# A change to a kernel

A Trainium2 kernel in raw Bass. Each change is traced through the code before it is run; then its result is given, and at the end why.

## The inputs

From the reference program:

~~~python
kernel_name = 'mk_xattn_seq_d2_seqx_r8_ae75f2'
~~~

The reference program's inputs, by name, type and shape:

~~~text
x: float32 [4, 256, 256]
ctx_2048: float32 [4, 256, 256]
mask_1x1xSxS2_fc1: float32 [1, 1, 256, 256]
mask_Bx1xSxS2_ff1: float32 [4, 1, 256, 256]
L0_xattn_ln1_s: float32 [256]
L0_xattn_ln1_b: float32 [256]
L0_xattn_w_qkv: float32 [256, 768]
L0_xattn_b_qkv: float32 [768]
L0_xattn_w_ao: float32 [256, 256]
L0_xattn_b_ao: float32 [256]
L0_xattn_ln2_s: float32 [256]
L0_xattn_ln2_b: float32 [256]
L0_xattn_w_q: float32 [256, 256]
L0_xattn_b_q: float32 [256]
L0_xattn_w_kv: float32 [256, 512]
L0_xattn_b_kv: float32 [512]
L0_xattn_w_co: float32 [256, 256]
L0_xattn_b_co: float32 [256]
L0_xattn_ln3_s: float32 [256]
L0_xattn_ln3_b: float32 [256]
L0_xattn_w1: float32 [256, 1024]
L0_xattn_b1: float32 [1024]
L0_xattn_w2: float32 [1024, 256]
L0_xattn_b2: float32 [256]
L1_xattn_ln1_scale: float32 [256]
L1_xattn_ln1_offset: float32 [256]
L1_xattn_wq1: float32 [256, 2048]
L1_xattn_bq1: float32 [2048]
L1_xattn_wk1: float32 [256, 2048]
L1_xattn_bk1: float32 [2048]
L1_xattn_wv1: float32 [256, 2048]
L1_xattn_bv1: float32 [2048]
L1_xattn_wo1: float32 [2048, 256]
L1_xattn_bo1: float32 [256]
L1_xattn_bias_k1: float32 [1, 1, 16, 128]
L1_xattn_bias_v1: float32 [1, 1, 16, 128]
L1_xattn_ln2_scale: float32 [256]
L1_xattn_ln2_offset: float32 [256]
L1_xattn_wq2: float32 [256, 2048]
L1_xattn_bq2: float32 [2048]
L1_xattn_wk2: float32 [256, 2048]
L1_xattn_bk2: float32 [2048]
L1_xattn_wv2: float32 [256, 2048]
L1_xattn_bv2: float32 [2048]
L1_xattn_wo2: float32 [2048, 256]
L1_xattn_bo2: float32 [256]
L1_xattn_bias_k2: float32 [1, 1, 16, 128]
L1_xattn_bias_v2: float32 [1, 1, 16, 128]
L1_xattn_ln_mlp_scale: float32 [256]
L1_xattn_ln_mlp_offset: float32 [256]
L1_xattn_w_fc1: float32 [256, 1024]
L1_xattn_b_fc1: float32 [1024]
L1_xattn_w_fc2: float32 [1024, 256]
L1_xattn_b_fc2: float32 [256]
~~~

## The kernel

This version passes the check below. Parts that the changes do not touch are left out, as marked.

~~~python
from contextlib import ExitStack
import concourse.bass as bass
import concourse.mybir as mybir
P = 128
B, S, D = 4, 256, 256
TOK = B * S
NT = TOK // P
KD = D // P
QT = S // P
H0, HD0 = 16, 16
H1, HD1 = 16, 128
FF = 1024
NF = FF // P
CH = 512
PAIRS = H1 // 2
PH = 2
STEPS = 2 * B
EPS = 1e-5
MASKED = 10000.0
HG = P // HD0
TURN_LAG, PV_LAG = 3, 4
SP = S + 2
VEC = {}
# ... lines 24 to 30 left out
NVEC = _at
ROWS = ("b_ao", "b_co", "b2", "bo1", "bo2", "b_fc2")
def build(nc, x_in, enc_in, mask_self, mask_cross, consts, vec_in, row_in, w_qkv_in, w_ao_in, w_q_in, w_kv_in,
          w_co_in, w1_in, w2_in, wf1_in, wf2_in, wqk_in, wv_in, wo_in, vb_in, out):
    f32, f32r = mybir.dt.float32, mybir.dt.float32r
    ALU = mybir.AluOpType
    ACT = mybir.ActivationFunctionType
    AX = mybir.AxisListType
    ds = bass.ds
    with ExitStack() as ctx:
        def sb(name, shape, dt=f32):
            return in_turn.enter_context(nc.sbuf_tensor(name, shape, dt))
        def sem(name):
            return ctx.enter_context(nc.semaphore(name))
        in_turn = ctx
        x_acc = sb("x_acc", [P, NT, D])
        encT = sb("encT", [P, KD, TOK], f32)
        encTh = sb("encTh", [P, KD, TOK], f32r)
        encTl = sb("encTl", [P, KD, TOK], f32r)
        const = sb("const", [P, P + HG])
        ident = const[:, 0:P]
        head_rows = [const[:, P + j:P + j + 1] for j in range(HG)]
        vec = sb("vec", [P, NVEC])
        row = sb("row", [1, len(ROWS), D])
        ones = sb("ones", [1, P])
        neg_half = sb("neg_half", [P, NT])
        zeros = sb("zeros", [P, 1])
        stats = sb("stats", [P, NT, 6])
        mean_var = sb("mean_var", [P, NT, 2])
        var_eps = sb("var_eps", [P, NT])
        rstd = sb("rstd", [P, NT])
        xn = sb("xn", [P, NT, D])
        w_up = sb("w_up", [P, KD, FF])
        w_down = sb("w_down", [P, NF, D])
        hT = sb("hT", [P, KD, TOK])
        enc_tok = hT[:, :, :].rearrange("p k (h n) -> p (k h) n", n=D)
        raw_qk = [sb(f"raw_qk{i}", [P, 2, KD, HD1]) for i in range(2)]
        raw_v = sb("raw_v", [P, KD, 2 * HD1])
        raw_o = sb("raw_o", [P, 2, D])
        raw_vb = sb("raw_vb", [P, 2, 2 * HD1])
        bkh = sb("bkh", [P, PH * H1], f32r)
        bkl = sb("bkl", [P, PH * H1], f32r)
        in_turn = ExitStack()
        gelu_h = sb("gelu_h", [P, NF, CH], f32r)
        in_turn.close()
        in_turn = ctx
        ch = sb("ch", [P, 2, TOK], f32r)
        cl = sb("cl", [P, 2, TOK], f32r)
        first = ExitStack()
        in_turn = first
        w_qkv = sb("w_qkv", [P, KD, 3 * D])
        w_ao = sb("w_ao", [P, KD, D])
        w_q = sb("w_q", [P, KD, D])
        w_kv = sb("w_kv", [P, KD, 2 * D])
        w_co = sb("w_co", [P, KD, D])
        hb = sb("hb", [P, KD, S])
        encb = sb("encb", [P, KD, S])
        q0h, q0l = sb("q0h", [P, KD, S], f32r), sb("q0l", [P, KD, S], f32r)
        kxh, kxl = sb("kxh", [P, KD, S], f32r), sb("kxl", [P, KD, S], f32r)
        kph = [sb(f"kph{i}", [P, S], f32r) for i in range(4)]
        kpl = [sb(f"kpl{i}", [P, S], f32r) for i in range(4)]
        v0 = sb("v0", [P, QT, H0, HD0 + P])
        msk_next, msk, pen = sb("msk_next", [P, QT, S]), sb("msk", [P, QT, S]), sb("pen", [P, QT, S])
        tm = [sb(f"tm{i}", [P, QT, S]) for i in range(2)]
        um = [sb(f"um{i}", [P, QT, S]) for i in range(2)]
        umin = sb("umin", [P, 2, QT])
        p0 = [sb(f"p0_{i}", [P, QT, S]) for i in range(2)]
        psum0 = sb("psum0", [P, 4, QT])
        rsum0 = sb("rsum0", [P, 4, QT])
        pn0 = [sb(f"pn0_{i}", [P, QT, S]) for i in range(4)]
        pt0 = [sb(f"pt0_{i}", [P, QT, S]) for i in range(2)]
        ct0 = sb("ct0", [P, KD, S])
        first.close()
        in_turn = ctx
        hTh = sb("hTh", [P, KD, TOK], f32r)
        hTl = sb("hTl", [P, KD, TOK], f32r)
        in_turn = ExitStack()
        w_up_h, w_up_l = sb("w_up_h", [P, KD, FF], f32r), sb("w_up_l", [P, KD, FF], f32r)
        w_down_h, w_down_l = sb("w_down_h", [P, NF, D], f32r), sb("w_down_l", [P, NF, D], f32r)
        gelu_l = sb("gelu_l", [P, NF, CH], f32r)
        gelu = [sb(f"gelu{i}", [P, CH]) for i in range(2)]
        in_turn.close()
        in_turn = ctx
        qh = sb("qh", [P, 2, TOK], f32r)
        ql = sb("ql", [P, 2, TOK], f32r)
# ... lines 116 to 131 left out
        rs = sb("rs", [P, 4, QT])
        pn = [sb(f"pn{i}", [P, QT, S]) for i in range(2)]
        pth = [sb(f"pth{i}", [P, QT, S], f32r) for i in range(2)]
        ptl = [sb(f"ptl{i}", [P, QT, S], f32r) for i in range(2)]
        bank = [ctx.enter_context(nc.psum_tensor(f"bank{i}", [P, CH], f32)) for i in range(8)]
        d_wqkv = sem("d_wqkv")
        d_x0 = sem("d_x0")
        d_x, d_enc, d_const, d_vec, d_row = sem("d_x"), sem("d_enc"), sem("d_const"), sem("d_vec"), sem("d_row")
        d_m, d_w0, d_up = sem("d_m"), sem("d_w0"), sem("d_up")
        d_up2 = sem("d_up2")
        d_qk = [sem("d_qk0"), sem("d_qk1")]
        d_v, d_o, d_vb, d_out = sem("d_v"), sem("d_o"), sem("d_vb"), sem("d_out")
        init = sem("init")
        enc_mm, enc_ev = sem("enc_mm"), sem("enc_ev")
        enc_hi, enc_lo = sem("enc_hi"), sem("enc_lo")
        ln_st, ln_mv, ln_eps, ln_rstd, ln_xn = (sem(n) for n in ("ln_st", "ln_mv", "ln_eps", "ln_rstd", "ln_xn"))
        ln_mm, ln_ev = sem("ln_mm"), sem("ln_ev")
        h_hi, h_lo = sem("h_hi"), sem("h_lo")
        a_encb, a_mask = sem("a_encb"), sem("a_mask")
        a_qmm, a_qev, a_kmm, a_kev, a_vmm, a_vev = (sem(n) for n in ("a_qmm", "a_qev", "a_kmm", "a_kev", "a_vmm", "a_vev"))
        a_kp, a_s, a_t, a_u, a_p, a_rs, a_pn, a_tmm, a_tev, a_pv, a_cev = (sem(n) for n in (
            "a_kp", "a_s", "a_t", "a_u", "a_p", "a_rs", "a_pn", "a_tmm", "a_tev", "a_pv", "a_cev"))
        a_qhi, a_khi = sem("a_qhi"), sem("a_khi")
        a_zero = sem("a_zero")
        a_omm, a_x = sem("a_omm"), sem("a_x")
# ... lines 157 to 165 left out
        PAST = 4
        def start_counts(eng, *signals):
            for signal in signals:
                eng.sem_inc(signal, PAST)
        def col(name, i=0):
            return vec[:, ds(VEC[name] + i, 1)]
        HALF = NT // 2
        def ln_l0(a, b):
            return (a, 2 * a, QT, 2 * b, 0)
        def ln_half(k, half):
            return (2 * B + 2 * k + half, 4 * B + NT * k + HALF * half, HALF, HALF * half, HALF * half)
        def before(a, kind, b):
            return (0, B - 1) if isinstance(a, int) and a == B else (kind, b - 1)
        def group_is_key(i):
            return i % 2 == 0
        def group_head(i):
            return (i % 4) // 2
        def held(eng, reg, value):
            if isinstance(value, int):
                return value
            eng.reg_mov(reg, value)
            return reg
        def all_l0(attention):
            def loop(eng):
                attention(0, 0, 0, True, (0, 1))
                with eng.Fori(1, B - 1) as b:
                    attention(b, 0, b, False, (0, b + 1))
                attention(B - 1, 0, B - 1, False, (1, 0))
                attention(B, 1, 0, False, (1, 1))
                with eng.Fori(1, B - 1) as b:
                    attention(b + B, 1, b, False, (1, b + 1))
                attention(2 * B - 1, 1, B - 1, False, None)
            return loop
        def weight_part(i):
            if i < NF // 2:
                at = slice(i * 2 * P, (i + 1) * 2 * P)
                return tuple(w[:, :, at] for w in (w_up, w_up_h, w_up_l))
            at = slice(2 * i - NF, 2 * i - NF + 2)
            return tuple(w[:, at, :] for w in (w_down, w_down_h, w_down_l))
        block = ctx.enter_context(nc.Block())
        @block.sync
        def _(sp):
            count_reg = sp.alloc_register()
            x_tiles = x_in.rearrange("(t p) d -> p t d", p=P)
            sp.dma_start(x_acc[:, 0:QT, :], x_tiles[:, 0:QT, :]).then_inc(d_x0, 16)
            sp.dma_start(const[:, :], consts).then_inc(d_const, 16)
            sp.dma_start(vec[:, :], vec_in).then_inc(d_vec, 16)
            sp.dma_start(w_qkv[:, :, :], w_qkv_in.rearrange("(k p) n -> p k n", p=P)).then_inc(d_wqkv, 16)
            sp.dma_start(msk_next[:, :, :], mask_self.rearrange("(t p) k -> p t k", p=P)).then_inc(d_m, 16)
            sp.dma_start(row[:, :, :], row_in).then_inc(d_row, 16)
            sp.dma_start(x_acc[:, QT:NT, :], x_tiles[:, QT:NT, :]).then_inc(d_x, 16)
            sp.dma_start(enc_tok, enc_in.rearrange("(t p) d -> p t d", p=P)).then_inc(d_enc, 16)
            for wt, src in ((w_ao, w_ao_in), (w_q, w_q_in), (w_kv, w_kv_in), (w_co, w_co_in)):
                sp.dma_start(wt[:, :, :], src.rearrange("(k p) n -> p k n", p=P)).then_inc(d_w0, 16)
            sp.dma_start(w_up[:, :, :], w1_in.rearrange("(k p) n -> p k n", p=P)).then_inc(d_up, 16)
            sp.dma_start(w_down[:, :, :], w2_in.rearrange("(k p) n -> p k n", p=P)).then_inc(d_up, 16)
            def load_pair(n, first):
                for i in range(2):
                    if not first:
                        sp.wait_ge(w_qk, n * 4 + 2 * i - 2)
                    sp.dma_start(raw_qk[i][:, :, :, :], wqk_in[ds(n * 2 + i, 1)].rearrange(
                        "a p (c k m) -> p (a c) k m", c=2, k=KD)).then_inc(d_qk[i], 16)
                    if i == 0:
# ... lines 229 to 234 left out
                        sp.dma_start(raw_vb[:, :, :], vb_in[ds(n, 1)].rearrange(
                            "a (c m) -> a c m", c=2).to_broadcast([P, 2, 2 * HD1])).then_inc(d_vb, 16)
                if not first:
                    sp.wait_ge(w_o, n * 2)
# ... lines 239 to 260 left out
        def _(pool):
            count_reg = pool.alloc_register()
            other_reg = pool.alloc_register()
            start_counts(pool, v_lo)
            pool.memset(ones[:, :], 1.0).then_inc(init, 1)
            pool.memset(neg_half[:, :], -0.5).then_inc(init, 1)
            pool.memset(zeros[:, :], 0.0).then_inc(init, 1)
            pool.wait_ge(init, 3)
            pool.wait_ge(d_vec, 16)
            pool.tensor_scalar(bkh[:, :], vec[:, VEC["bias_k"]:VEC["bias_k"] + PH * H1], 1.0, 1.0,
                               ALU.mult, ALU.mult).then_inc(init, 1)
            pool.wait_ge(init, 4)
            pool.tensor_tensor(bkl[:, :], vec[:, VEC["bias_k"]:VEC["bias_k"] + PH * H1], bkh[:, :],
                               ALU.subtract).then_inc(init, 1)
            def layer_norm(call):
                c, t0, n, _, at = call
                count = held(pool, count_reg, t0 + n)
                pool.wait_ge(init, 3)
                pool.wait_ge(ln_mv, count)
                pool.tensor_scalar(var_eps[:, at:at + n], mean_var[:, at:at + n, 1], 1.0, EPS, ALU.mult,
                                   ALU.add).then_inc(ln_eps, 1)
                pool.wait_ge(ln_eps, c + 1)
                pool.tensor_tensor(rstd[:, at:at + n], var_eps[:, at:at + n], neg_half[:, 0:n], ALU.pow).then_inc(ln_rstd, 1)
            pool.wait_ge(d_const, 16)
            def key_rows(g, h, unit):
                if h % HG == 0:
                    count = held(pool, count_reg, unit + 1)
                else:
                    count = None
                if isinstance(g, int) and g < 4:
                    used = None
                else:
                    used = held(pool, other_reg, g - 3)
                pool.wait_ge(init, 3)
                if count is not None:
                    pool.wait_ge(a_kev, count)
                if used is not None:
                    pool.wait_ge(a_s, used)
                for dst, src in ((kph, kxh), (kpl, kxl)):
                    pool.tensor_scalar(dst[h % 4][:, :], src[:, h // HG, :], head_rows[h % HG],
                                       -float(HD0) ** -0.5, ALU.mult, ALU.mult).then_inc(a_kp, 1)
            def normalise(g, h):
                count = held(pool, count_reg, g + 1)
                turned = None if isinstance(g, int) and g < 4 else held(pool, other_reg, g - 3)
                pool.wait_ge(init, 3)
                pool.wait_ge(a_rs, count)
                if turned is not None:
                    pool.wait_ge(a_tmm, turned)
                for t in range(QT):
                    pool.tensor_scalar(pn0[h % 4][:, t, :], p0[h % 2][:, t, :], rsum0[:, h % 4, t:t + 1], 1.0,
                                       ALU.mult, ALU.mult).then_inc(a_pn, 1)
            def attention0(a, kind, b, first, next):
                g = a * H0
                if first:
                    layer_norm(ln_l0(0, 0))
                    key_rows(0, 0, 0)
                    key_rows(1, 1, 0)
                for s in range(H0):
                    if s + 2 < H0:
                        key_rows(g + s + 2, s + 2, a * 2 + (s + 2) // HG)
                    elif next is not None:
                        key_rows(g + s + 2, s + 2 - H0, a * 2 + 2)
                    if s >= 1:
                        normalise(g + s - 1, s - 1)
                    elif not first:
                        normalise(g - 1, H0 - 1)
                    if s == 5 and next is not None:
                        layer_norm(ln_l0(a + 1, 0))
                        if next[0] == 1:
                            pool.wait_ge(enc_ev, NT)
                            pool.wait_ge(a_vmm, a * 2 + 2)
                            pool.tensor_copy(encb[:, :, :], encT[:, :, ds(next[1] * S, S)]).then_inc(a_encb, 1)
                    if s == 5 and next is None:
                        layer_norm(ln_half(0, 0))
                if next is None:
                    normalise(g + H0 - 1, H0 - 1)
            all_l0(attention0)(pool)
            def mlp_weights_lo(m, parts):
                for i in parts:
                    raw, hi, lo = weight_part(i)
                    pool.wait_ge(m_whi, NF * m + i + 1)
                    pool.tensor_tensor(lo, raw, hi, ALU.subtract).then_inc(m_wlo, 1)
            mlp_weights_lo(0, range(NF // 2))
            layer_norm(ln_half(0, 1))
            mlp_weights_lo(0, range(NF // 2, NF))
            pool.wait_ge(enc_hi, 1)
            pool.tensor_tensor(encTl[:, :, :], encT[:, :, :], encTh[:, :, :], ALU.subtract).then_inc(enc_lo, 1)
            layer_norm(ln_half(1, 0))
            def split_lo(lo, raw, hi, s):
                pool.tensor_tensor(lo, raw, hi, ALU.subtract).then_inc(s, 1)
            def qk_lo(n, i):
                pool.wait_ge(w_qk, n * 4 + 2 * i + 1)
                split_lo(wqk_l[i][:, :, :, :], raw_qk[i][:, :, :, :], wqk_h[i][:, :, :, :], w_qk)
            def v_lo_(n):
                pool.wait_ge(w_v, n * 2 + 1)
                split_lo(wv_l[:, :, :], raw_v[:, :, :], wv_h[:, :, :], w_v)
            def v_bias_(n):
                pool.wait_ge(d_vb, n * 16 + 16)
                pool.wait_ge(v_t, PAST + n * 4)
                split_lo(v_bias[:, :], raw_vb[:, 0, :], raw_vb[:, 1, :], w_vb)
            def o_lo_(n):
                pool.wait_ge(w_o, n * 2 + 1)
                split_lo(wo_l[:, :, :], raw_o[:, :, :], wo_h[:, :, :], w_o)
            def key_bias(n, c, scores_done):
                count = held(pool, count_reg, PAST + scores_done)
                pool.wait_ge(init, 3)
                pool.wait_ge(s_mm, count)
                for dst, src in ((kh, bkh), (kl, bkl)):
                    pool.tensor_copy(dst[:, :, 2 * c:2 * c + 2, S:SP], src[:, ds(n * 2, 2)].unsqueeze(
                        2).unsqueeze(3).to_broadcast([P, 2, 2, 2])).then_inc(kb, 1)
            def norm(g, s):
                count = held(pool, count_reg, g + 1)
                turned = held(pool, other_reg, PAST + g - 1)
                pool.wait_ge(init, 3)
                pool.wait_ge(t_mm, turned)
                pool.wait_ge(s_rs, count)
                for t in range(QT):
                    pool.tensor_scalar(pn[s % 2][:, t, :], pr[s % 4][:, t, 0:S], rs[:, s % 4, t:t + 1], 1.0,
                                       ALU.mult, ALU.mult).then_inc(s_pn, 1)
            def value_lo(n, j):
                pool.wait_ge(v_hi, n * 4 + j + 1)
                pool.tensor_tensor(vl[:, 2 * j:2 * j + 2, :], vt[j % 2][:, :, :], vh[:, 2 * j:2 * j + 2, :],
                                   ALU.subtract).then_inc(v_lo, 1)
            def pair(n, first, last):
                for s in range(STEPS):
# ... lines 386 to 425 left out
                pair(n0 + (PAIRS - 1), False, True)
                layer_norm(ln_half(ph + 2, 0))
            mlp_weights_lo(1, range(NF // 2))
            layer_norm(ln_half(PH + 1, 1))
            mlp_weights_lo(1, range(NF // 2, NF))
        @block.scalar
        def _(act):
            count_reg = act.alloc_register()
            start_counts(act, s_exp)
            act.wait_ge(init, 3)
            act.activation(v0[:, :, :, HD0:HD0 + P], zeros[:, 0:1].unsqueeze(2).unsqueeze(3).to_broadcast(
                [P, QT, H0, P]), ACT.Copy).then_inc(a_zero, 1)
            act.wait_ge(d_vec, 16)
            def ln_out(call, dst, banks, scale, offset):
                _, t0, n, _, at = call
                for j in range(n // 2):
                    count = held(act, count_reg, t0 // 2 + j + 1)
                    act.wait_ge(d_vec, 16)
                    act.wait_ge(ln_mm, count)
                    for k in range(KD):
                        act.activation(dst[:, k, (at + 2 * j) * P:(at + 2 * j + 2) * P],
                                       bank[banks[j]][:, k * S:(k + 1) * S],
                                       ACT.Identity, bias=offset(k), scale=scale(k)).then_inc(ln_ev, 1)
                    if dst is hT:
                        act.wait_ge(ln_ev, t0 + 2 * j + 2)
                        tokens = slice((at + 2 * j) * P, (at + 2 * j + 2) * P)
                        act.activation(hTh[:, :, tokens], hT[:, :, tokens], ACT.Copy).then_inc(h_hi, 1)
            def queries(unit, kind):
                u, m = unit
                act.wait_ge(a_qmm, u + 1)
                act.activation(q0h[:, m, :], bank[7 - m][:, 0:S], ACT.Identity,
                               bias=col(("bq_s", "bq_c")[kind], m), scale=1.0).then_inc(a_qhi, 1)
            def keys(unit, kind):
                u, m = unit
                act.wait_ge(a_kmm, u + 1)
                act.activation(kxh[:, m, :], bank[6 + m][:, 0:S], ACT.Identity,
                               bias=col(("bk_s", "bk_c")[kind], m), scale=1.0).then_inc(a_khi, 1)
            def vals(unit):
                u, m = unit
                act.wait_ge(a_vmm, u + 1)
                for t in range(QT):
                    act.activation(v0[:, t, m * HG:(m + 1) * HG, 0:HD0], bank[7 - m][:, t * P:(t + 1) * P].rearrange(
                        "p (h d) -> p h d", h=HG), ACT.Copy).then_inc(a_vev, 1)
            def context(unit, kind):
                u, m = unit
                act.wait_ge(a_pv, u * HG + HG)
                act.activation(ct0[:, m, :], bank[4 + m][:, 0:S], ACT.Identity,
                               bias=col(("bv_s", "bv_c")[kind], m), scale=1.0).then_inc(a_cev, 1)
            def attention0(a, kind, b, first, next):
                g = a * H0
                def normed(a, kind):
                    names = (("ln1_s", "ln1_b"), ("ln2_s", "ln2_b"))[kind]
                    ln_out(ln_l0(a, 0), hb, (6,), lambda k: col(names[0], k), lambda k: col(names[1], k))
                def pt(g, h):
                    act.wait_ge(a_tmm, g + 1)
                    if not (isinstance(g, int) and g < 2):
                        act.wait_ge(a_pv, g - 1)
                    act.activation(pt0[h % 2][:, :, :], bank[2 + h % 2][:, :], ACT.Copy).then_inc(a_tev, 1)
                if first:
                    normed(0, 0)
                    queries((0, 0), 0)
                    keys((0, 0), 0)
                    vals((0, 0))
                for s in range(H0):
                    if s >= TURN_LAG or not first:
                        pt(g + s - TURN_LAG, (s - TURN_LAG) % H0)
                    act.wait_ge(a_u, (g + s) * 2 + 2)
                    if not (isinstance(g, int) and g + s < 2):
                        act.wait_ge(a_pn, (g + s) * 2 - 2)
                    for t in range(QT):
                        act.activation(p0[s % 2][:, t, :], um[s % 2][:, t, :], ACT.Exp, bias=umin[:, s % 2, t:t + 1],
                                       scale=-1.0, accum_out=psum0[:, s % 4, t:t + 1]).then_inc(a_p, 1)
                    if first and s < NT // 2:
                        act.wait_ge(enc_mm, s + 1)
                        for k in range(KD):
                            act.activation(encT[:, k, 2 * s * P:(2 * s + 2) * P], bank[5][:, k * S:(k + 1) * S],
                                           ACT.Copy).then_inc(enc_ev, 1)
                    if s == 1:
                        queries((a * 2 + 1, 1), kind)
                    if s == 2:
                        keys((a * 2 + 1, 1), kind)
                    if s == 4:
                        vals((a * 2 + 1, 1))
                        if not first:
                            context((a * 2 - 1, 1), before(a, kind, b)[0])
                    if s == 7 and next is not None:
                        normed(a + 1, next[0])
                    if s == 9 and next is not None:
                        queries((a * 2 + 2, 0), next[0])
                    if s == 10 and next is not None:
                        keys((a * 2 + 2, 0), next[0])
                    if s == 12:
                        context((a * 2, 0), kind)
                        if next is not None:
                            vals((a * 2 + 2, 0))
                if next is None:
                    for s in range(TURN_LAG):
                        pt(g + H0 + s - TURN_LAG, H0 + s - TURN_LAG)
                    context((a * 2 + 1, 1), kind)
            all_l0(attention0)(act)
            def mlp(call, m, func, scale, offset, bias):
                for i in range(NF):
                    if i == NF // 2:
                        ln_out(ln_half(call, 0), hT, (6, 7), scale, offset)
                    raw, hi, _ = weight_part(i)
                    act.activation(hi, raw, ACT.Copy).then_inc(m_whi, 1)
                for c in range(TOK // CH):
                    if c == 1:
# ... lines 534 to 549 left out
            def proj_hi(n, i, turn=None, bk=6):
                grp, head = n * 8 + (i if turn is None else turn), n * 2 + group_head(i)
                hh, c = group_head(i), i // 4
                count = held(act, count_reg, PAST + grp + 1)
                act.wait_ge(d_vec, 16)
                act.wait_ge(g_mm, count)
                if group_is_key(i):
                    act.activation(kh[:, hh, 2 * c:2 * c + 2, 0:S], bank[bk][:, :].rearrange(
                        "p (b s) -> p b s", b=2), ACT.Identity, bias=col("bk", head), scale=1.0).then_inc(g_hi, 1)
                else:
                    act.activation(qh[:, hh, c * CH:(c + 1) * CH], bank[bk][:, :], ACT.Identity,
                                   bias=col("bq", head), scale=1.0).then_inc(g_hi, 1)
            def split_hi(hi, raw, loaded, count, s):
                act.wait_ge(loaded, count)
                act.activation(hi, raw, ACT.Copy).then_inc(s, 1)
            def v_weights(n):
                act.wait_ge(v_mm, PAST + n * 4)
                split_hi(wv_h[:, :, :], raw_v[:, :, :], d_v, n * 16 + 16, w_v)
            def o_weights(n):
                act.wait_ge(o_mm, PAST + n * 4)
                split_hi(wo_h[:, :, :], raw_o[:, :, :], d_o, n * 16 + 16, w_o)
            def qk_weights(n, i, groups_done):
                act.wait_ge(g_mm, PAST + groups_done)
                split_hi(wqk_h[i][:, :, :, :], raw_qk[i][:, :, :, :], d_qk[i], n * 16 + 16, w_qk)
            def value_hi(n, j):
                act.wait_ge(v_t, PAST + n * 4 + j + 1)
                act.activation(vh[:, 2 * j:2 * j + 2, :], vt[j % 2][:, :, :], ACT.Copy).then_inc(v_hi, 1)
            def pt_hi(g, s):
                act.wait_ge(t_mm, PAST + g + 1)
                act.activation(pth[s % 2][:, :, :], bank[4][:, :], ACT.Copy).then_inc(t_hi, 1)
            def ctx_hi(g, s, n):
                hh, b = s % 2, s // 2
                count = held(act, count_reg, PAST + g + 1)
                act.wait_ge(d_vec, 16)
                act.wait_ge(pv_mm, count)
                act.activation(ch[:, hh, b * S:(b + 1) * S], bank[5][:, 0:S], ACT.Identity,
                               bias=col("bias_v", n * 2 + hh), scale=1.0).then_inc(c_hi, 1)
            def exps(g, s):
                act.wait_ge(s_nm, g + 1)
                for t in range(QT):
                    act.activation(pr[s % 4][:, t, :], bank[2 * (s % 2) + t][:, 0:S + 1], ACT.Exp,
                                   bias=nm[:, s % 4, t:t + 1], scale=float(HD1) ** -0.5,
                                   accum_out=sums[:, s % 4, t:t + 1]).then_inc(s_exp, 1)
            def normed_half(ph, half):
                call = ln_half(ph + 1, half)
                ln_out(call, hT, ((2, 3), (7, 5))[half], lambda k: col("lnx_s", ph * 2 + k),
                       lambda k: col("lnx_b", ph * 2 + k))
# ... lines 597 to 659 left out
        def _(dve):
# ... lines 661 to 663 left out
            def ln_stats(call):
                c, t0, n, x0, at = call
                for t in range(n):
                    dve.bn_stats(stats[:, at + t, :], x_acc[:, ds(x0 + t, 1), :].rearrange(
                        "p a d -> p (a d)")).then_inc(ln_st, 1)
                for t in range(n):
                    count = held(dve, count_reg, t0 + t + 1)
                    dve.wait_ge(d_x0, 16)
                    dve.wait_ge(ln_st, count)
                    dve.bn_aggr(mean_var[:, at + t, :], stats[:, at + t, :]).then_inc(ln_mv, 1)
            def ln_rows(call):
                c, t0, n, x0, at = call
                dve.wait_ge(ln_rstd, c + 1)
                if not (isinstance(c, int) and c == 0):
                    dve.wait_ge(ln_mm, t0 // 2 if n == QT or (isinstance(c, int) and c == 2 * B) else
                                (t0 - HALF) // 2)
                for t in range(n):
                    dve.tensor_scalar(xn[:, at + t, :], x_acc[:, ds(x0 + t, 1), :].rearrange("p a d -> p (a d)"),
                                      mean_var[:, at + t, 0:1], rstd[:, at + t:at + t + 1], ALU.subtract,
                                      ALU.mult).then_inc(ln_xn, 1)
            def layer_norm(call):
                ln_stats(call)
                ln_rows(call)
            def queries(unit, kind):
                u, m = unit
                dve.wait_ge(a_qhi, u + 1)
                dve.scalar_tensor_tensor(out=q0l[:, m, :], in0=bank[7 - m][:, 0:S], scalar=col(("bq_s", "bq_c")[kind], m),
                                         in1=q0h[:, m, :], op0=ALU.add, op1=ALU.subtract).then_inc(a_qev, 1)
            def keys(unit, kind):
                u, m = unit
                dve.wait_ge(a_khi, u + 1)
                dve.scalar_tensor_tensor(out=kxl[:, m, :], in0=bank[6 + m][:, 0:S], scalar=col(("bk_s", "bk_c")[kind], m),
                                         in1=kxh[:, m, :], op0=ALU.add, op1=ALU.subtract).then_inc(a_kev, 1)
            def take_mask(i, a):
                if i > 0:
                    loaded = held(dve, count_reg, i * 16 + 16)
                    used = held(dve, other_reg, a * (2 * H0))
                    dve.wait_ge(d_x, 16)
                    dve.wait_ge(a_u, used)
                    dve.wait_ge(d_m, loaded)
                else:
                    dve.wait_ge(d_m, 16)
                dve.tensor_copy(msk[:, :, :], msk_next[:, :, :]).then_inc(a_mask, 1)
                dve.tensor_scalar(pen[:, :, :], msk_next[:, :, :], -MASKED, MASKED, ALU.mult,
                                  ALU.add).then_inc(a_mask, 1)
                dve.wait_ge(a_mask, i * 2 + 2)
            def add_out0(a, b):
                dve.wait_ge(a_omm, a + 1)
                xs = x_acc[:, ds(b * QT, QT), :]
                dve.tensor_tensor(xs, xs, bank[7][:, :].rearrange("p (t d) -> p t d", t=QT), ALU.add).then_inc(a_x, 1)
            def row_sums(g, h):
                dve.wait_ge(a_p, g * 2 + 2)
                dve.reciprocal(rsum0[:, h % 4, :], psum0[:, h % 4, :]).then_inc(a_rs, 1)
            def attention0(a, kind, b, first, next):
                if first:
                    layer_norm(ln_l0(0, 0))
                    queries((0, 0), 0)
                    keys((0, 0), 0)
                    take_mask(0, 0)
                elif kind == 1:
                    take_mask(b + 1, a)
                for s in range(H0):
                    g = a * H0 + s
                    if s == 2:
                        queries((a * 2 + 1, 1), kind)
                    if s == 3:
                        keys((a * 2 + 1, 1), kind)
                    if s == 10 and next is not None:
                        queries((a * 2 + 2, 0), next[0])
                    if s == 11 and next is not None:
                        keys((a * 2 + 2, 0), next[0])
                    dve.wait_ge(a_s, g + 1)
                    dve.tensor_tensor(tm[s % 2][:, :, :].rearrange("p t k -> p (t k)"), bank[s % 2][:, :],
                                      msk[:, :, :].rearrange("p t k -> p (t k)"), ALU.mult).then_inc(a_t, 1)
                    count = held(dve, count_reg, g + 1)
                    used = None if isinstance(g, int) and g < 2 else held(dve, other_reg, g * 2 - 2)
                    dve.wait_ge(a_mask, 2)
                    if used is not None:
                        dve.wait_ge(a_p, used)
                    dve.wait_ge(a_t, count)
                    for t in range(QT):
                        dve.tensor_tensor_reduce(um[s % 2][:, t, :], tm[s % 2][:, t, :], pen[:, t, :], 1.0,
                                                 3.0e38, ALU.add, ALU.min, umin[:, s % 2, t:t + 1]).then_inc(a_u, 1)
                    if s >= 1 or not first:
                        row_sums(g - 1, (s - 1) % H0)
                    if s == 4 and first:
                        dve.wait_ge(d_x, 16)
                    if s == 4 and next is not None:
                        if next[0] == 1:
                            count = held(dve, count_reg, a - 2)
                            dve.wait_ge(d_x, 16)
                            dve.wait_ge(a_x, count)
                        ln_stats(ln_l0(a + 1, next[1]))
                    if s == 6 and next is not None:
                        ln_rows(ln_l0(a + 1, next[1]))
                    if s == 4 and next is None:
                        dve.wait_ge(a_x, a - 1)
                        ln_stats(ln_half(0, 0))
                    if s == 6 and next is None:
                        ln_rows(ln_half(0, 0))
                    if s == 7 and not first:
                        add_out0(a - 1, before(a, kind, b)[1])
                if next is None:
                    row_sums(a * H0 + H0 - 1, H0 - 1)
                    add_out0(a, b)
                    dve.wait_ge(a_x, a + 1)
# ... lines 770 to 773 left out
            def hT_lo(call, half):
                for j in range(2):
                    dve.wait_ge(h_hi, 4 * call + 2 * half + j + 1)
                    at = slice((2 * half + j) * S, (2 * half + j + 1) * S)
                    dve.tensor_tensor(hTl[:, :, at], hT[:, :, at], hTh[:, :, at], ALU.subtract).then_inc(h_lo, 1)
            def mlp(call, m):
                ln_stats(ln_half(call, 1))
# ... lines 781 to 783 left out
                for c in range(TOK // CH):
                    for f in range(NF):
# ... lines 786 to 791 left out
                        dve.tensor_tensor(gelu_l[:, f, :], gelu[f % 2][:, :], gelu_h[:, f, :],
                                          ALU.subtract).then_inc(m_glo, 1)
                    if c == 0:
                        hT_lo(call, 1)
                    for j in range(2):
# ... lines 797 to 799 left out
                        dve.tensor_tensor(xs, xs, bank[4 + j][:, :].rearrange("p (t d) -> p t d", t=2),
                                          ALU.add).then_inc(m_x, 1)
                    if c == 0 and m == 0:
                        dve.wait_ge(m_x, 2)
# ... lines 804 to 806 left out
            def proj_lo(n, i, turn=None, bk=6):
                head, hh, c = n * 2 + group_head(i), group_head(i), i // 4
                dve.wait_ge(g_hi, n * 8 + (i if turn is None else turn) + 1)
                if group_is_key(i):
                    dve.scalar_tensor_tensor(out=kl[:, hh, 2 * c:2 * c + 2, 0:S],
                                             in0=bank[bk][:, :].rearrange("p (b s) -> p b s", b=2),
                                             scalar=col("bk", head), in1=kh[:, hh, 2 * c:2 * c + 2, 0:S],
                                             op0=ALU.add, op1=ALU.subtract).then_inc(g_lo, 1)
                else:
                    dve.scalar_tensor_tensor(out=ql[:, hh, c * CH:(c + 1) * CH], in0=bank[bk][:, :],
                                             scalar=col("bq", head), in1=qh[:, hh, c * CH:(c + 1) * CH],
                                             op0=ALU.add, op1=ALU.subtract).then_inc(g_lo, 1)
            def pt_lo(g, s):
                dve.wait_ge(t_hi, g + 1)
                dve.tensor_tensor(ptl[s % 2][:, :, :].rearrange("p t k -> p (t k)"), bank[4][:, :],
                                  pth[s % 2][:, :, :].rearrange("p t k -> p (t k)"), ALU.subtract).then_inc(t_lo, 1)
            def ctx_lo(g, s, n):
                hh, b = s % 2, s // 2
                dve.wait_ge(c_hi, g + 1)
                dve.scalar_tensor_tensor(out=cl[:, hh, b * S:(b + 1) * S], in0=bank[5][:, 0:S],
                                         scalar=col("bias_v", n * 2 + hh), in1=ch[:, hh, b * S:(b + 1) * S],
                                         op0=ALU.add, op1=ALU.subtract).then_inc(c_lo, 1)
            def row_max(g, s):
                dve.wait_ge(s_mm, PAST + g + 1)
                for t in range(QT):
                    dve.tensor_reduce(mx[:, s % 4, t:t + 1], bank[2 * (s % 2) + t][:, 0:S + 1], AX.X,
                                      ALU.max).then_inc(s_max, 1)
                dve.wait_ge(s_max, g * 2 + 2)
                dve.tensor_scalar(nm[:, s % 4, :], mx[:, s % 4, :], -float(HD1) ** -0.5, None,
                                  ALU.mult).then_inc(s_nm, 1)
            def row_recip(g, s):
                dve.wait_ge(s_exp, PAST + g * 2 + 2)
                dve.reciprocal(rs[:, s % 4, :], sums[:, s % 4, :]).then_inc(s_rs, 1)
            def values(n, j):
                dve.wait_ge(w_vb, n + 1)
                dve.wait_ge(v_lo, PAST + n * 4 + j - 1)
                dve.wait_ge(v_mm, PAST + n * 4 + j + 1)
                dve.tensor_tensor(vt[j % 2][:, :, :], bank[7][:, :].rearrange("p (t m) -> p t m", t=2),
                                  v_bias[:, :].unsqueeze(1).to_broadcast([P, 2, 2 * HD1]), ALU.add).then_inc(v_t, 1)
            def add_out(n, j):
                dve.wait_ge(o_mm, PAST + n * 4 + j + 1)
                xs = x_acc[:, 2 * j:2 * j + 2, :]
                dve.tensor_tensor(xs, xs, bank[7][:, :].rearrange("p (t d) -> p t d", t=2),
                                  ALU.add).then_inc(o_x, 1)
            def pair(n, first, last, ph=None):
                for s in range(STEPS):
# ... lines 853 to 913 left out
        def _(pe):
# ... lines 915 to 917 left out
            pe.wait_ge(d_const, 16)
            def mm3(dst, lh, ll, rh, rl, start, stop):
                pe.matmul(dst, lh, rh, start=start, stop=False)
                pe.matmul(dst, ll, rh, start=False, stop=False)
                return pe.matmul(dst, lh, rl, start=False, stop=stop)
            def transposes(src, j, bk, signal):
                for k in range(KD):
                    for t in range(2):
                        last = pe.transpose(bank[bk][:, k * S + t * P:k * S + (t + 1) * P],
                                            src[:, 2 * j + t, k * P:(k + 1) * P], ident)
                last.then_inc(signal, 1)
            def layer_norm(call, banks):
                _, t0, n, _, at = call
                for j in range(n // 2):
                    pe.wait_ge(ln_xn, t0 + 2 * j + 2)
                    transposes(xn, at // 2 + j, banks[j], ln_mm)
            def mm_bias(dst, r, first=True):
                pe.matmul(dst, ones[0:1, :], row[0:1, ds(r, 1), :].rearrange("p a d -> p (a d)"),
                          start=first, stop=False)
            def source(kind):
                return ((w_qkv, D, 2 * D, hb), (w_kv, 0, D, encb))[kind]
            def queries(unit, kind):
                u, m = unit
                wq = (w_qkv, w_q)[kind]
                for k in range(KD):
                    last = pe.matmul(bank[7 - m][:, 0:S], wq[:, k, m * P:(m + 1) * P], hb[:, k, :],
                                     start=(k == 0), stop=(k == KD - 1))
                last.then_inc(a_qmm, 1)
            def keys(unit, kind):
                u, m = unit
                w, koff, _, src = source(kind)
                for k in range(KD):
                    last = pe.matmul(bank[6 + m][:, 0:S], w[:, k, koff + m * P:koff + (m + 1) * P], src[:, k, :],
                                     start=(k == 0), stop=(k == KD - 1))
                last.then_inc(a_kmm, 1)
            def vals(unit, kind):
                u, m = unit
                w, _, voff, src = source(kind)
                for t in range(QT):
                    for k in range(KD):
                        last = pe.matmul(bank[7 - m][:, t * P:(t + 1) * P], src[:, k, t * P:(t + 1) * P],
                                         w[:, k, voff + m * P:voff + (m + 1) * P], start=(k == 0), stop=(k == KD - 1))
                last.then_inc(a_vmm, 1)
            def scores0(a, s):
                g = a * H0 + s
                if s % HG == 0:
                    pe.wait_ge(a_qev, a * 2 + s // HG + 1)
                pe.wait_ge(a_kp, g * 2 + 2)
                if not (isinstance(g, int) and g < 2):
                    pe.wait_ge(a_t, g - 1)
                for t in range(QT):
                    last = mm3(bank[s % 2][:, t * S:(t + 1) * S], q0h[:, s // HG, t * P:(t + 1) * P],
                               q0l[:, s // HG, t * P:(t + 1) * P], kph[s % 4][:, :], kpl[s % 4][:, :], True, True)
                last.then_inc(a_s, 1)
            def turn0(g, h):
                pe.wait_ge(a_pn, g * 2 + 2)
                if not (isinstance(g, int) and g < 2):
                    pe.wait_ge(a_tev, g - 1)
                for kt in range(QT):
                    for t in range(QT):
                        last = pe.transpose(bank[2 + h % 2][:, kt * S + t * P:kt * S + (t + 1) * P],
                                            pn0[h % 4][:, t, kt * P:(kt + 1) * P], ident)
                last.then_inc(a_tmm, 1)
            def pv0(a, h):
                g, m, j = a * H0 + h, h // HG, h % HG
                if j == 0:
                    pe.wait_ge(a_vev, a * 4 + 2 * m + 2)
                    if not (isinstance(a, int) and a == 0):
                        pe.wait_ge(a_cev, a * 2 + m - 1)
                pe.wait_ge(a_tev, g + 1)
                at = h * (HD0 + P) - j * HD0
                for kt in range(QT):
                    last = pe.matmul(bank[4 + m][:, 0:S],
                                     v0[:, kt, :, :].rearrange("p h d -> p (h d)")[:, at:at + P],
                                     pt0[h % 2][:, kt, :], start=(j == 0 and kt == 0),
                                     stop=(j == HG - 1 and kt == QT - 1))
                last.then_inc(a_pv, 1)
            def out0(a, kind, t):
                if t == 0:
                    pe.wait_ge(a_cev, a * 2 + 2)
                    if not (isinstance(a, int) and a == 0):
                        pe.wait_ge(a_x, a)
                mm_bias(bank[7][:, t * D:(t + 1) * D], kind)
                for k in range(KD):
                    last = pe.matmul(bank[7][:, t * D:(t + 1) * D], ct0[:, k, t * P:(t + 1) * P],
                                     (w_ao, w_co)[kind][:, k, :], start=False, stop=(k == KD - 1))
                if t == QT - 1:
                    last.then_inc(a_omm, 1)
            def attention0(a, kind, b, first, next):
                if first:
                    layer_norm(ln_l0(0, 0), (6,))
                    pe.wait_ge(ln_ev, 2)
                    pe.wait_ge(d_wqkv, 16)
                    queries((0, 0), 0)
                    keys((0, 0), 0)
                    pe.wait_ge(a_qev, 1)
                    vals((0, 0), 0)
                for s in range(H0):
                    if isinstance(a, int) and a == 0 and s == 4:
                        pe.wait_ge(d_w0, 4 * 16)
                    scores0(a, s)
                    if s >= TURN_LAG:
                        turn0(a * H0 + s - TURN_LAG, s - TURN_LAG)
                    elif not first:
                        turn0(a * H0 + s - TURN_LAG, s - TURN_LAG + H0)
                    if s >= PV_LAG:
                        pv0(a, s - PV_LAG)
                    elif not first:
                        pv0(a - 1, s - PV_LAG + H0)
                    if first and s < NT // 2:
                        if s == 0:
                            pe.wait_ge(d_enc, 16)
                        else:
# ... lines 1031 to 1055 left out
                                pe.wait_ge(a_encb, a - (B - 2))
                            keys((a * 2 + 2, 0), next[0])
                        if s == 12:
                            pe.wait_ge(a_qev, a * 2 + 3)
                            vals((a * 2 + 2, 0), next[0])
                if next is None:
                    for s in range(H0, H0 + PV_LAG):
                        if s - TURN_LAG < H0:
                            turn0(a * H0 + s - TURN_LAG, s - TURN_LAG)
                        pv0(a, s - PV_LAG)
                    for t in range(QT):
                        out0(a, kind, t)
            pe.wait_ge(d_row, 16)
            pe.wait_ge(init, 3)
            pe.wait_ge(a_zero, 1)
            all_l0(attention0)(pe)
            def mlp(call, m, bias_row):
                layer_norm(ln_half(call, 0), (6, 7))
                for c in range(TOK // CH):
                    pe.wait_ge(h_lo, 4 * call + 2 * c + 2)
                    for f in range(NF):
                        n = (2 * m + c) * NF + f
                        if c > 0 or f >= 4:
                            pe.wait_ge(m_gelu, n - 3)
                        if c == 0 and f % 2 == 0:
# ... lines 1081 to 1105 left out
            def proj(n, i, bk=6):
                hh, c, w = group_head(i), i // 4, int(group_is_key(i))
                src_h, src_l = ((hTh, hTl), (encTh, encTl))[w]
                for k in range(KD):
                    last = mm3(bank[bk][:, :], wqk_h[hh][:, w, k, :], wqk_l[hh][:, w, k, :],
                               src_h[:, k, c * CH:(c + 1) * CH], src_l[:, k, c * CH:(c + 1) * CH],
                               k == 0, k == KD - 1)
                last.then_inc(g_mm, 1)
            def scores(g, s):
                hh, b = s % 2, s // 2
                pe.wait_ge(s_exp, PAST + g * 2 - 2)
                for t in range(QT):
                    at = b * S + t * P
                    last = mm3(bank[2 * (s % 2) + t][:, 0:SP], qh[:, hh, at:at + P], ql[:, hh, at:at + P],
                               kh[:, hh, b, :], kl[:, hh, b, :], True, True)
                last.then_inc(s_mm, 1)
            def turn(g, s):
                pe.wait_ge(t_lo, PAST + g)
                pe.wait_ge(s_pn, g * 2 + 2)
                for kt in range(QT):
                    for t in range(QT):
                        last = pe.transpose(bank[4][:, kt * S + t * P:kt * S + (t + 1) * P],
                                            pn[s % 2][:, t, kt * P:(kt + 1) * P], ident)
                last.then_inc(t_mm, 1)
            def pv(g, s, n):
                hh, b = s % 2, s // 2
                pe.wait_ge(t_lo, PAST + g + 1)
                if hh == 0:
                    pe.wait_ge(v_lo, PAST + n * 4 + b + 1)
                pe.wait_ge(c_lo, PAST + g)
                for kt in range(QT):
                    last = mm3(bank[5][:, 0:S], vh[:, 2 * b + kt, hh * P:(hh + 1) * P],
                               vl[:, 2 * b + kt, hh * P:(hh + 1) * P], pth[s % 2][:, kt, :], ptl[s % 2][:, kt, :],
                               kt == 0, kt == QT - 1)
                last.then_inc(pv_mm, 1)
            def values(n, j, free, count):
                pe.wait_ge(free, PAST + count)
                for t in range(2):
                    at = (2 * j + t) * P
                    for k in range(KD):
                        last = mm3(bank[7][:, t * S:(t + 1) * S], encTh[:, k, at:at + P],
                                   encTl[:, k, at:at + P], wv_h[:, k, :], wv_l[:, k, :], k == 0, k == KD - 1)
                last.then_inc(v_mm, 1)
            def attn_out(n, j, free, count, bias_row=None):
                context = held(pe, count_reg, PAST + n * STEPS + 2 * j + 2)
                out = held(pe, other_reg, PAST + count)
                pe.wait_ge(d_row, 16)
                pe.wait_ge(free, out)
                pe.wait_ge(c_lo, context)
# ... lines 1155 to 1254 left out
def kernel(**inputs):
# ... lines 1256 to 1262 left out
    def cols(v):
        return v.reshape(-1, P).T
# ... lines 1265 to 1277 left out
    row = _np.stack([L0["b_ao"], L0["b_co"], L0["b2"], L1["bo1"], L1["bo2"], L1["b_fc2"]])[None]
    rows_of = _np.arange(P)[:, None] // HD0 == _np.arange(HG)[None]
    consts = _np.concatenate([_np.eye(P), rows_of], axis=1).astype(_np.float32)
    def heads(w):
        return w.reshape(KD, P, H1, HD1).transpose(2, 1, 0, 3)
# ... lines 1283 to 1300 left out
    for name, v in feeds.items():
        v = _np.ascontiguousarray(v)
        arrays[f"in_{name}"] = v
        args.append(nc.dram_tensor(f"in_{name}", v.shape, _mybir.dt.from_np(v.dtype), kind="ExternalInput").ap())
    out = nc.dram_tensor("out_x", (TOK, D), _mybir.dt.float32, kind="ExternalOutput").ap()
# ... lines 1306 to 1309 left out
~~~

## The check

Each version is built for the chip and then run in the instruction-level simulator with its race detector on. The run must end, and the outputs must be finite and agree with the reference within bounds. A version can fail by a data race, a semaphore race, a deadlock, NaN or inf, wrong values, a read of memory that it has not written, or a refusal by the build. The simulator fills memory that was never written with NaN and refuses most reads of bytes that still belong to an earlier tile.

## Change 1, to the kernel above

~~~diff
--- before.py
+++ after.py
@@ -51,8 +51,9 @@
         ident = const[:, 0:P]
         head_rows = [const[:, P + j:P + j + 1] for j in range(HG)]
         vec = sb("vec", [P, NVEC])
-        row = sb("row", [1, len(ROWS), D])
-        ones = sb("ones", [1, P])
+        row_hi_lo = sb("row_hi_lo", [2, len(ROWS), D], f32r)
+        ones = sb("ones", [2, P])
+        ones_r = sb("ones_r", [2, P], f32r)
         neg_half = sb("neg_half", [P, NT])
         zeros = sb("zeros", [P, 1])
         stats = sb("stats", [P, NT, 6])
@@ -72,6 +73,10 @@
         bkl = sb("bkl", [P, PH * H1], f32r)
         in_turn = ExitStack()
         gelu_h = sb("gelu_h", [P, NF, CH], f32r)
+        in_turn.close()
+        in_turn = ExitStack()
+        row = sb("row", [2, len(ROWS), D])
+        row_h = sb("row_h", [2, len(ROWS), D], f32r)
         in_turn.close()
         in_turn = ctx
         ch = sb("ch", [P, 2, TOK], f32r)
@@ -100,6 +105,7 @@
         pn0 = [sb(f"pn0_{i}", [P, QT, S]) for i in range(4)]
         pt0 = [sb(f"pt0_{i}", [P, QT, S]) for i in range(2)]
         ct0 = sb("ct0", [P, KD, S])
+        row_top = sb("row_top", [2, len(ROWS), D])
         first.close()
         in_turn = ctx
         hTh = sb("hTh", [P, KD, TOK], f32r)
@@ -141,6 +147,7 @@
         d_up2 = sem("d_up2")
         d_qk = [sem("d_qk0"), sem("d_qk1")]
         d_v, d_o, d_vb, d_out = sem("d_v"), sem("d_o"), sem("d_vb"), sem("d_out")
+        b_ones, b_hi, b_lo, b_top, b_rows = (sem(n) for n in ("b_ones", "b_hi", "b_lo", "b_top", "b_rows"))
         init = sem("init")
         enc_mm, enc_ev = sem("enc_mm"), sem("enc_ev")
         enc_hi, enc_lo = sem("enc_hi"), sem("enc_lo")
@@ -210,9 +217,9 @@
             sp.dma_start(x_acc[:, 0:QT, :], x_tiles[:, 0:QT, :]).then_inc(d_x0, 16)
             sp.dma_start(const[:, :], consts).then_inc(d_const, 16)
             sp.dma_start(vec[:, :], vec_in).then_inc(d_vec, 16)
+            sp.dma_start(row[:, :, :], row_in.to_broadcast([2, len(ROWS), D])).then_inc(d_row, 16)
             sp.dma_start(w_qkv[:, :, :], w_qkv_in.rearrange("(k p) n -> p k n", p=P)).then_inc(d_wqkv, 16)
             sp.dma_start(msk_next[:, :, :], mask_self.rearrange("(t p) k -> p t k", p=P)).then_inc(d_m, 16)
-            sp.dma_start(row[:, :, :], row_in).then_inc(d_row, 16)
             sp.dma_start(x_acc[:, QT:NT, :], x_tiles[:, QT:NT, :]).then_inc(d_x, 16)
             sp.dma_start(enc_tok, enc_in.rearrange("(t p) d -> p t d", p=P)).then_inc(d_enc, 16)
             for wt, src in ((w_ao, w_ao_in), (w_q, w_q_in), (w_kv, w_kv_in), (w_co, w_co_in)):
@@ -313,6 +320,9 @@
                 g = a * H0
                 if first:
                     layer_norm(ln_l0(0, 0))
+                    pool.wait_ge(b_hi, 1)
+                    pool.tensor_scalar(row_top[:, :, :], row_h[:, :, :], ident[0:2, 0:1], 1.0, ALU.mult,
+                                       ALU.mult).then_inc(b_top, 1)
                     key_rows(0, 0, 0)
                     key_rows(1, 1, 0)
                 for s in range(H0):
@@ -435,6 +445,9 @@
             act.wait_ge(init, 3)
             act.activation(v0[:, :, :, HD0:HD0 + P], zeros[:, 0:1].unsqueeze(2).unsqueeze(3).to_broadcast(
                 [P, QT, H0, P]), ACT.Copy).then_inc(a_zero, 1)
+            act.activation(ones_r[:, :], ones[:, :], ACT.Copy).then_inc(b_ones, 1)
+            act.wait_ge(d_row, 16)
+            act.activation(row_h[:, :, :], row[:, :, :], ACT.Copy).then_inc(b_hi, 1)
             act.wait_ge(d_vec, 16)
             def ln_out(call, dst, banks, scale, offset):
                 _, t0, n, _, at = call
@@ -717,6 +730,12 @@
             def attention0(a, kind, b, first, next):
                 if first:
                     layer_norm(ln_l0(0, 0))
+                    dve.wait_ge(b_hi, 1)
+                    dve.tensor_tensor(row[:, :, :], row[:, :, :], row_h[:, :, :], ALU.subtract).then_inc(b_lo, 1)
+                    dve.wait_ge(b_lo, 1)
+                    dve.wait_ge(b_top, 1)
+                    dve.scalar_tensor_tensor(out=row_hi_lo[:, :, :], in0=row[:, :, :], scalar=ident[0:2, 1:2],
+                                             in1=row_top[:, :, :], op0=ALU.mult, op1=ALU.add).then_inc(b_rows, 1)
                     queries((0, 0), 0)
                     keys((0, 0), 0)
                     take_mask(0, 0)
@@ -932,7 +951,7 @@
                     pe.wait_ge(ln_xn, t0 + 2 * j + 2)
                     transposes(xn, at // 2 + j, banks[j], ln_mm)
             def mm_bias(dst, r, first=True):
-                pe.matmul(dst, ones[0:1, :], row[0:1, ds(r, 1), :].rearrange("p a d -> p (a d)"),
+                pe.matmul(dst, ones_r[:, :], row_hi_lo[:, ds(r, 1), :].rearrange("p a d -> p (a d)"),
                           start=first, stop=False)
             def source(kind):
                 return ((w_qkv, D, 2 * D, hb), (w_kv, 0, D, encb))[kind]
@@ -1015,6 +1034,8 @@
                 for s in range(H0):
                     if isinstance(a, int) and a == 0 and s == 4:
                         pe.wait_ge(d_w0, 4 * 16)
+                        pe.wait_ge(b_ones, 1)
+                        pe.wait_ge(b_rows, 1)
                     scores0(a, s)
                     if s >= TURN_LAG:
                         turn0(a * H0 + s - TURN_LAG, s - TURN_LAG)
@@ -1065,7 +1086,6 @@
                         pv0(a, s - PV_LAG)
                     for t in range(QT):
                         out0(a, kind, t)
-            pe.wait_ge(d_row, 16)
             pe.wait_ge(init, 3)
             pe.wait_ge(a_zero, 1)
             all_l0(attention0)(pe)
~~~

### Trace

1. Hunks in order.
 - `row` leaves the persistent area. `row_hi_lo` [2, 6, 256] f32r takes its place, `ones` becomes [2, 128], and `ones_r` [2, 128] f32r is new.
 - `row` and `row_h` [2, 6, 256] go into a temporary stack after `gelu_h` closes, which itself closes before `ch`.
 - `row_top` joins the `first` stack after `ct0`.
 - Semaphores `b_ones`, `b_hi`, `b_lo`, `b_top`, `b_rows` are added.
 - The row DMA broadcasts to 2 partitions and is issued earlier.
 - Pool writes `row_top`. Act writes `ones_r` and `row_h`. DVE rewrites `row` in place and writes `row_hi_lo`.
 - `mm_bias` takes `ones_r` and `row_hi_lo`.
 - PE waits on `b_ones` and `b_rows` at s == 4 of a == 0, and PE's early `d_row` wait goes.

2. Layout. `row` is 6·256·4 = 6144 B per partition, and so is `row_h`, 12288 B together. `gelu_h` is 8·512·4 = 16384 B. `ch` plus `cl` is 2·8192 = 16384 B, at the same start. So `row` and `row_h` lie under `gelu_h`, `ch` and `cl`, not under `w_qkv`, which starts after `cl`. `row_top` follows `ct0`, so no live tile of `first` shares it.

3. Space. Persistent growth is `ones_r`, 512 B; `row_hi_lo` replaces 6144 B by 6144 B, and `ones` still costs 512 B. The `first` tiles add up to 16384 (weights) + 4096 + 4096 + 4096 + 8192 (`hb` to `kpl`) + 18432 (`v0`) + 6144 + 8192 + 80 + 4096 + 8192 + 4096 + 2048 = 88144 B, then 94288 B with `row_top`. The common part is near 84500 B plus 16384 B for `ch` and `cl`, so the `first` phase stands near 195000 B, against about 208 KiB. The later attention phase has left-out tiles, so its total cannot be formed; it grows by 512 B only.

4. DMA operand. `row_in` is [1, 6, 256] by `_np.stack([...])[None]`, and `to_broadcast([2, len(ROWS), D])` widens the leading 1. The destination names each element once and the source repeats, which the Trainium skill permits for a DMA. It uses 2 engines, yet the full 16 still arrive on `d_row`. Its earlier place on SP depends on no wait.

5. Act. Is `ones` written when `ones_r` reads it? `act.wait_ge(init, 3)` stands above, and the first three increments of `init` are the three memsets; the fourth comes only after Pool's own wait for 3. Both partitions of `ones` are filled by `ones[:, :]`. `act.wait_ge(d_row, 16)` precedes the read of `row`. Act then signals `b_hi` = 1.

6. Pool. `layer_norm(ln_l0(0, 0))` waits for `ln_mv`, then `b_hi` ≥ 1 releases the read of `row_h`. The scalar `ident[0:2, 0:1]` needs `const`; `pool.wait_ge(d_const, 16)` runs before `all_l0(attention0)(pool)`. All operands are in SBUF and start at partition 0. Result: `row_top` partition 0 = hi·1, partition 1 = hi·0 = 0, finite because every element of `row_h` is written.

7. DVE. `b_hi` ≥ 1 means Act has finished reading `row`, and Act had itself seen `d_row`, so the in-place subtract follows both the DMA and Act's read. Pool never reads `row`, so its `row_h` read may run beside the subtract: two reads of `row_h`. Does the second DVE instruction see a stale `row`? The Trainium skill warns that the drain does not make same-engine read-after-write safe; `dve.wait_ge(b_lo, 1)` supplies the semaphore.

8. Does DVE read `ident` before its load? No `d_const` wait is printed beside it. `dve.wait_ge(b_top, 1)` follows a Pool instruction that was issued after `d_const` reached 16, so the chain runs DMA, Pool, DVE. The same wait orders `row_top`. `in0` and `in1` both start at partition 0, hence no quadrant mismatch of the kind the Trainium skill says can hang VectorE.

9. Values. Partition 0: lo·`ident[0,1]` + hi = lo·0 + hi. Partition 1: lo·`ident[1,1]` + 0 = lo. The f32r output holds the already rounded hi exactly and a rounded lo. The matmul with ones over K = 2 gives hi + lo, within one rounding of lo of the old bias. `ones_r` holds 1.0 on both partitions, so nothing is counted twice.

10. Matmul legality. `ones_r[:, :]` is [2, 128] and the moving side is [2, 256], both f32r, both starting at partition 0, both written by instructions whose outputs are f32r. The output is fp32, 256 columns, half a bank. `start=first` opens the group, and the fp32 `ct0` matmuls add with `start=False`; PSUM accumulates fp32 whichever operand dtype was used.

11. Is `row_hi_lo` ready at the first `mm_bias`? The first printed user is `out0`. It needs a complete context: for a = 0 it waits `a_cev` ≥ 2, and the increment for unit (a·2 + 1) comes, under `if not first`, from the next trip on Act. PE's s == 4 waits in trip a = 0 come earlier in its program, so `b_rows` ≥ 1 and `b_ones` ≥ 1 are met before `out0(0, ...)`. Part of `attention0` is left out, so the exact slot of its `out0` call is unseen. `attn_out` and the MLP come after `all_l0` on the same queue. The removed `d_row` wait is replaced by the chain DMA, Act, DVE, `b_rows`.

12. Could the new waits close a cycle? Act's `b_hi` depends only on `init` and DMAs. Pool waits for `ln_mv` (DVE `ln_stats`), then `b_hi`; DVE's `ln_rows` waits `ln_rstd`, which Pool issues before `b_top`; then DVE waits `b_top`, which needs nothing more from DVE. `key_rows(0, 0, 0)` waits `a_kev` from DVE's `keys`, which follows `b_rows`. PE reaches s = 4 after those. No cycle. Each new semaphore gets one increment and a wait for 1.

13. Reuse of the temporary bytes. Could `gelu_h` or `ch` be written while `row` or `row_h` is still read? The last readers finish before `b_rows` (Pool's read of `row_h` through `b_top`). PE waits on it at a = 0, s = 4, and that trip's `scores0` feeds `a_s`, DVE's `a_u` and Act's exps, so Act's later `gelu_h` or `ch` write and DVE's `cl` write come afterwards. `row_top` is likewise dead before any tile following `first.close()` is used; those writers run after the layer 0 attention on chains from PE.

14. Weighing. No fault is found. The riskiest access is the read of `row_hi_lo` by `mm_bias`, closed by `pe.wait_ge(b_rows, 1)`; next is the overlay of `row` on `gelu_h` and `ch`, closed by the same wait and the chain behind it. What remains open is the left-out part of the layout, where only 512 B were added. The forecast is that the version passes.

Verdict before the run: it passes the check (chance of passing: 90 in 100).

### Result

The version passed the check.

## Why change 1 passed

A near version read memory that it had not written, or went out of bounds:

~~~text
RuntimeError: Attempt to read data for sbuf tensor w_co (id: 42) accessed memory that's potentially conflicting with
  - w_up_h (line 42, 
~~~

From that version to this one:

~~~diff
--- before.py
+++ after.py
@@ -84,5 +84,4 @@
         first = ExitStack()
         in_turn = first
-        row_top = sb("row_top", [2, len(ROWS), D])
         w_qkv = sb("w_qkv", [P, KD, 3 * D])
         w_ao = sb("w_ao", [P, KD, D])
@@ -107,4 +106,5 @@
         pt0 = [sb(f"pt0_{i}", [P, QT, S]) for i in range(2)]
         ct0 = sb("ct0", [P, KD, S])
+        row_top = sb("row_top", [2, len(ROWS), D])
         first.close()
         in_turn = ctx
~~~

The easiest place to break was the position of `row_top` in the `first` stack. `first` starts where `hTh` later starts. The five layer 0 weights take 6144 + 2048 + 2048 + 4096 + 2048 = 16384 B, and `w_co` is bytes 14336 to 16384. `hTh` and `hTl` also take 16384 B, so `w_up_h` begins just where `w_co` ends.

In the near version `row_top` (6·256·4 = 6144 B) came first and pushed `w_co` to 20480 to 22528, inside `w_up_h` (16384 to 24576). The message names exactly `w_co` and `w_up_h`. The likely path is this: after `context((a * 2 + 1, 1), kind)` Act goes on to `act.activation(hi, raw, ACT.Copy)`, whose first four parts write `w_up_h`. PE reads `w_co` in `out0` only after that context's `a_cev`. No printed wait holds Act for `out0`; the call of Act's `mlp` is left out.

With `row_top` declared after `ct0` no offset moves: `w_up_h` lies over `hb`, `encb`, `q0h` and `q0l`, whose reads precede the last `a_pv` that Act waits for. `w_co` lies under `hTl`, written only after `h_hi`, which follows `ln_mm` transposes queued on PE behind `out0`. The rule comes from the code's stack layout and the message.

The trace in hindsight. The forecast was right. Its reasons close the new bias chain (steps 5 to 12) but not the layout risk that the near version exposed. Step 2 comes closest, with `row_top` after `ct0`, yet asks only who shares its bytes, not which older tiles an insertion would move.

Step 13 is false in "those writers run after the layer 0 attention on chains from PE". Act's first `w_up_h` parts show no wait for `out0`, so they can overlap layer 0's last output product; `row_top` itself is still dead by then.

Step 3's 88144 and 94288 B recount correctly. The pass settles its open space total for this build. Step 11 rested partly on the left-out slot of `out0`. The chip was not run.

To carry over. When a tile is added to a stack whose bytes later tiles reuse, recompute the offsets of every tile declared after it and check each new overlap against the last reader's wait; appending at the end leaves the earlier overlaps as they were.
